# A change to a kernel

A Trainium2 kernel in raw Bass. Each change is traced through the code before it is run; then its result is given, and at the end why.

## The inputs

From the reference program:

~~~python
kernel_name = 'mk_conv_preact_d2_conv_nhwc768_r2_3e757d'
~~~

The reference program's inputs, by name, type and shape:

~~~text
x: float32 [4, 32, 32, 384]
L0_conv_in_proj_w: float32 [384, 384]
L0_conv_conv_w: float32 [192, 1, 3, 3]
L0_conv_conv_b: float32 [192]
L0_conv_x_proj_w: float32 [4, 56, 192]
L0_conv_dt_projs_w: float32 [4, 192, 24]
L0_conv_dt_projs_b: float32 [4, 192]
L0_conv_A_logs: float32 [768, 16]
L0_conv_Ds: float32 [768]
L0_conv_out_norm_g: float32 [192]
L0_conv_out_norm_b: float32 [192]
L0_conv_out_proj_w: float32 [384, 192]
L1_conv_router_w: float32 [4, 384]
L1_conv_router_b: float32 [4]
L1_conv_fc1_w: float32 [4, 96, 384]
L1_conv_fc1_b: float32 [4, 96]
L1_conv_fc2_w: float32 [4, 384, 96]
L1_conv_fc2_b: float32 [4, 384]
~~~

## The kernel

This version passes the check below. Parts that the changes do not touch are left out, as marked.

~~~python
from contextlib import ExitStack
import concourse.bass as bass
from concourse import mybir
F32 = mybir.dt.float32
BF16 = mybir.dt.bfloat16
ALU = mybir.AluOpType
ACT = mybir.ActivationFunctionType
AX_X = mybir.AxisListType.X
P = 128
BATCH = 4
HW = 32
L = HW * HW
C = 384
NC = C // P
GN_GROUPS = 32
DI = 192
HALF = DI - P
N = 16
R = 24
DIRS = 4
KIND = 3
PAIRS = BATCH // 2
TT = L // P
PAD = HW + 2
EXPERTS = 4
HID = 96
BANK = 512
PIECES = 3
PR = 32
KEPT = ("wout", "gam", "bet", "wr", "rb", "w1", "b1", "w2", "b2", "spread", "eyeb")
UNIT = N
GROUP = 2 * UNIT
PROJ = 4
GROUPS = PAIRS * 2 * KIND
RING = 4
CROW_RING = 8
HC_RING = 8
LAG = 5
AHEAD = 2
C_AHEAD = 3
PREP = 3
LN2 = 0.693147
LOG_MAX = 80.0
def need(eng, semaphore, value):
    if isinstance(value, int) and value <= 0:
        return
    eng.wait_ge(semaphore, value)
def neighbours(chunk):
    assert C // GN_GROUPS <= P
    return [c for c in range(NC) if abs(c - chunk) <= 1]
def halves():
    return [slice(q * BANK, (q + 1) * BANK) for q in range(L // BANK)]
def load_unit(sp, d, unit, shared, s, rows):
    bc_row, kind, dts_row, par_row, u_row = rows
    for dst, src, arrived in (
        (unit["dtr"][:, s], d["dts_flat"][bass.ds(dts_row, 1)], "dt_loads"),
        (unit["wdt"][:, s], d["wdt"][bass.ds(par_row, 1)], "dt_loads"),
        (unit["par"][:, s], d["par"][bass.ds(par_row, 1)], "dt_loads"),
        (unit["u"][:, s], d["u_flat"][bass.ds(u_row, 1)], "loads"),
        (unit["bc"][:, s, 0], d["bc_flat"][bass.ds(bc_row, 1)], "loads"),
        (unit["bc"][:, s, 1], d["bc_flat"][bass.ds(bc_row + 1, 1)], "loads"),
        (unit["pick"][:, s], d["pick"][bass.ds(kind, 1)], "loads"),
    ):
        sp.dma_start(dst, src.rearrange("a p l -> p (a l)")).then_inc(shared[arrived][s], 16)
def rows_of(g, s):
    po, kind = g // KIND, g % KIND
    k = po % 2 + 2 * s
    return (po * 2 + s) * 2, kind, po * 2 + s, k * KIND + kind, g
def unit_buffers(keep):
    area = keep["area"]
    return dict(
        u=area[:, 0:2],
        dtr=area[0:2 * PR, 2:4],
        bc=area[0:PIECES * PR, 4:6].bitcast(BF16).rearrange("p s (m l) -> p s m l", m=2),
        pick=area[0:PIECES * PR, 6:8].bitcast(BF16),
        wdt=keep["wdt"], par=keep["par"],
    )
def head(nc, d, keep, keep_from, shared):
    with ExitStack() as ctx:
        def sb(name, shape, dt=F32):
            return ctx.enter_context(nc.sbuf_tensor("h_" + name, shape, dt))
        def sem(name):
            return ctx.enter_context(nc.semaphore("h_" + name))
        eye, gavg = keep["eye"], keep["gavg"]
        win = sb("win", [P, NC, C])
        wx = sb("wx", [P, 4, P])
        conv_p = sb("conv_p", [P, KIND, 10])
        xin = [keep["area"][:, KIND * i:KIND * (i + 1)].rearrange("p a l -> p (a l)").rearrange("p (t c) -> p t c", c=C)
               for i in range(2)]
        xt = sb("xt", [P, 2, NC, L])
        xn = sb("xn", [P, 2, NC, L])
        xpad = sb("xpad", [P, KIND, PAD, PAD])
        acc = sb("acc", [P, KIND, L])
        xc = sb("xc", [P, KIND, L])
        xct = sb("xct", [P, KIND, L])
        zt = sb("zt", [P, TT, 2 * DI])
        hi = sb("hi", [2 * PR, 2, L], BF16)
        mid = sb("mid", [2 * PR, 2, L], BF16)
        lo = sb("lo", [2 * PR, 2, L], BF16)
        rest = sb("rest", [2 * PR, L])
        dts = sb("dts", [P, 2, L])
        st = sb("st", [P, NC, 2, 6])
        mv = sb("mv", [P, BATCH, NC, 2])
        gmean = sb("gmean", [P, BATCH, NC])
        dev = sb("dev", [P, BATCH, NC])
        chan_var = sb("chan_var", [P, BATCH, NC])
        rstd = sb("rstd", [P, BATCH, NC])
        std = sb("std", [P, BATCH, NC])
        eps = sb("eps", [P, 1])
        big = [ctx.enter_context(nc.psum_tensor(f"h_big{i}", [P, L], F32)) for i in range(2)]
        pz = [ctx.enter_context(nc.psum_tensor(f"h_pz{i}", [P, BANK], F32)) for i in range(2)]
        pst = ctx.enter_context(nc.psum_tensor("h_pst", [P, BANK], F32))
        weights_in = {name: sem(f"{name}_in") for name in ("eye", "gavg", "win", "conv_p", "wx")}
        x_in = [sem(f"x_in{b}") for b in range(BATCH)]
        xt_out = [sem(f"xt_out{b}") for b in range(BATCH)]
        borders = sem("borders")
        turned = sem("turned")
        xt_ready = sem("xt_ready")
        chan_stats = sem("chan_stats")
        mean_sums = sem("mean_sums")
        var_stats = sem("var_stats")
        var_sums = sem("var_sums")
        std_ready = sem("std_ready")
        xn_ready = sem("xn_ready")
        xh_done = sem("xh_done")
        xpad_ready = sem("xpad_ready")
        z_done = sem("z_done")
        z_ready = sem("z_ready")
        z_out = sem("z_out")
        convolved = [sem(f"convolved{kind}") for kind in range(KIND)]
        xc_ready = sem("xc_ready")
        xct_ready = sem("xct_ready")
        u_out = sem("u_out")
        xd_done = sem("xd_done")
        hi_ready = sem("hi_ready")
        rest_ready = sem("rest_ready")
        mid_ready = sem("mid_ready")
        lo_ready = sem("lo_ready")
        bc_out = [sem(f"bc_out{i}") for i in range(2)]
        U_STORED = 16 * 2 * KIND
        block = ctx.enter_context(nc.Block())
        def xd(pair, k):
            return pair * PROJ + k
        def use_t(b, c):
            return b * NC + c if b < 3 else b * NC + c + KIND
        def use_x(pair, kind):
            return 3 * NC + kind if pair == 0 else BATCH * NC + KIND + kind
        def use_p(pair, k):
            return BATCH * NC + PAIRS * KIND + xd(pair, k)
        emptied = {}
        for b in range(BATCH):
            for c in range(NC):
                emptied[use_t(b, c)] = (xt_ready, b * NC + c + 1)
        for pair in range(PAIRS):
            for kind in range(KIND):
                emptied[use_x(pair, kind)] = (xpad_ready, pair * KIND + kind + 1)
            for k in range(PROJ):
                emptied[use_p(pair, k)] = (mid_ready, xd(pair, k) + 1)
        @block.sync
        def _(sp):
            def store_z(pair):
                sp.wait_ge(z_ready, TT * (pair + 1))
                sp.dma_start(d["sz"][pair], zt[:]).then_inc(z_out, 16)
            def weights(**tiles):
                for name, t in tiles.items():
                    sp.dma_start(t[:], d[name]).then_inc(weights_in[name], 16)
            weights(eye=eye)
            for b in range(BATCH):
                if b >= 2:
                    sp.wait_ge(turned, NC * (b - 1))
                sp.dma_start(xin[b % 2], d["x"][b].rearrange("(t p) c -> p t c", p=P)).then_inc(x_in[b], 16)
                if b == 0:
                    weights(gavg=gavg)
                if b == 1:
                    weights(win=win, conv_p=conv_p, wx=wx)
            for b in range(BATCH):
                sp.wait_ge(xt_ready, NC * (b + 1))
                sp.dma_start(d["xt"][b].rearrange("c p l -> p c l"), xt[:, b % 2]).then_inc(xt_out[b], 16)
                if b == 1:
                    for name, src in keep_from.items():
                        sp.dma_start(keep[name][:], src).then_inc(shared["kept_in"], 16)
            for pair in range(PAIRS):
                if pair:
                    sp.wait_ge(turned, NC * BATCH)
                    sp.wait_ge(u_out, U_STORED)
                    for i in range(2):
                        sp.wait_ge(bc_out[i], 16 * 4 * PROJ // 2)
                    load_unit(sp, d, unit_buffers(keep), shared, 0, rows_of(0, 0))
                store_z(pair)
                for o, (t, ready) in enumerate(((xc, xc_ready), (xct, xct_ready))):
                    for kind in range(KIND):
                        sp.wait_ge(ready, pair * KIND + kind + 1)
                        sp.dma_start(d["u"][pair, o, kind], t[:, kind]).then_inc(u_out, 16)
                for k in range(PROJ):
                    i, o, m = xd(pair, k), k // 2, k % 2
                    sp.wait_ge(lo_ready, i + 1)
                    for piece, t in enumerate((hi, mid, lo)):
                        at = piece * PR + m * N
                        sp.dma_start(d["bc"][pair, o, :, at:at + N], t[:, i % 2]).then_inc(bc_out[i % 2], 16)
                    sp.dma_start(d["dts"][pair, o, :, m * PR:(m + 1) * PR], dts[2 * PR:P, i % 2]).then_inc(bc_out[i % 2], 16)
            for b in range(BATCH):
                sp.wait_ge(xt_out[b], 16)
            sp.wait_ge(z_out, 16 * PAIRS)
            sp.wait_ge(u_out, U_STORED * PAIRS)
            for i in range(2):
                sp.wait_ge(bc_out[i], 16 * 4 * PAIRS * PROJ // 2)
        @block.tensor
        def _(pe):
            pe.wait_ge(weights_in["eye"], 16)
            def big_for(use):
                if use >= 2:
                    pe.wait_ge(*emptied[use - 2])
                return big[use % 2]
            def transposes(b):
                pe.wait_ge(x_in[b], 16)
                for c in range(NC):
                    buf = big_for(use_t(b, c))
                    for t in range(TT):
                        mm = pe.transpose(buf[:, t * P:(t + 1) * P], xin[b % 2][:, t, c * P:(c + 1) * P], eye[:])
                    mm.then_inc(turned, 1)
            def averages(b, step):
                if b == 0:
                    pe.wait_ge(weights_in["gavg"], 16)
                if step == 0:
                    pe.wait_ge(chan_stats, b + 1)
                    if b == 3:
                        pe.wait_ge(var_stats, b)
                    else:
                        need(pe, std_ready, b)
                else:
                    pe.wait_ge(var_stats, b + 1 if b < 2 else BATCH)
                for co in range(NC):
                    near = neighbours(co)
                    for ci in near:
                        rhs = mv[:, b, ci, 0:1] if step == 0 else chan_var[:, b, ci:ci + 1]
                        col = (b * 2 + step) * NC + co
                        mm = pe.matmul(pst[:, col:col + 1], gavg[:, ci * NC + co], rhs,
                                       start=(ci == near[0]), stop=(ci == near[-1]))
                mm.then_inc((mean_sums, var_sums)[step], 1)
            def in_proj_x(pair):
                pe.wait_ge(xn_ready, 2 * (pair + 1))
                pe.wait_ge(weights_in["win"], 16)
                for kind in range(KIND):
                    buf = big_for(use_x(pair, kind))
                    for q in halves():
                        if kind < 2:
                            for c in range(NC):
                                mm = pe.matmul(buf[:, q], win[:, c, 0:P], xn[:, kind, c, q], start=(c == 0), stop=(c == NC - 1))
                        else:
                            for b in range(2):
                                for c in range(NC):
                                    mm = pe.matmul(buf[b * HALF:(b + 1) * HALF, q], win[:, c, P:DI], xn[:, b, c, q],
                                                   start=(c == 0), stop=(c == NC - 1))
                    mm.then_inc(xh_done, 1)
            def in_proj_z(pair, tiles):
                for t in tiles:
                    i = pair * TT + t
                    need(pe, z_ready, i - 1)
                    for b in range(2):
                        for c in range(NC):
                            mm = pe.matmul(pz[i % 2][:, b * DI:(b + 1) * DI], xn[:, b, c, t * P:(t + 1) * P], win[:, c, DI:C],
                                           start=(c == 0), stop=(c == NC - 1))
                    mm.then_inc(z_done, 1)
            def x_proj(pair, tiles):
                for k in tiles:
                    o, b = k // 2, k % 2
                    src = xct if o else xc
                    pe.wait_ge(xct_ready if o else xc_ready, KIND * (pair + 1))
                    pe.wait_ge(weights_in["wx"], 16)
                    buf = big_for(use_p(pair, k))
                    rest_rows = slice(b * HALF, (b + 1) * HALF)
                    for q in halves():
                        pe.matmul(buf[:, q], wx[:, 2 * o], src[:, b, q], start=True, stop=False)
                        mm = pe.matmul(buf[:, q], wx[rest_rows, 2 * o + 1], src[rest_rows, 2, q], start=False, stop=True)
                    mm.then_inc(xd_done, 1)
            transposes(0)
            transposes(1)
            for b in range(2):
                averages(b, 0)
                averages(b, 1)
            transposes(2)
            in_proj_x(0)
            transposes(3)
            in_proj_z(0, range(0, 1))
            averages(2, 0)
            in_proj_z(0, range(1, 2))
            averages(3, 0)
            in_proj_z(0, range(2, 4))
            averages(2, 1)
            averages(3, 1)
            in_proj_z(0, range(4, TT))
            in_proj_x(1)
            x_proj(0, range(0, 2))
            in_proj_z(1, range(0, 4))
            x_proj(0, range(2, PROJ))
            in_proj_z(1, range(4, TT))
            x_proj(1, range(PROJ))
        @block.scalar
        def _(act):
            def copy_xt(b):
                for c in range(NC):
                    act.wait_ge(turned, b * NC + c + 1)
                    if b >= 2:
                        act.wait_ge(xt_out[b - 2], 16)
                        act.wait_ge(xn_ready, b - 1)
                    nc.scalar.copy(xt[:, b % 2, c], big[use_t(b, c) % 2][:]).then_inc(xt_ready, 1)
            def root(b):
                act.wait_ge(var_sums, b + 1 if b < 2 else BATCH)
                nc.scalar.activation(std[:, b], pst[:, (b * 2 + 1) * NC:(b * 2 + 2) * NC], ACT.Sqrt,
                                     bias=eps[:]).then_inc(std_ready, 1)
            def fill_xpad(pair, kinds):
                act.wait_ge(borders, 1)
                for kind in kinds:
                    act.wait_ge(xh_done, pair * KIND + kind + 1)
                    need(act, convolved[kind], pair * 9)
                    nc.scalar.copy(xpad[:, kind, 1:HW + 1, 1:HW + 1],
                                   big[use_x(pair, kind) % 2][:].rearrange("p (h w) -> p h w", h=HW)).then_inc(xpad_ready, 1)
            def silu_z(pair, tiles):
                for t in tiles:
                    i = pair * TT + t
                    act.wait_ge(z_done, i + 1)
                    need(act, z_out, 16 * pair)
                    nc.scalar.activation(zt[:, t], pz[i % 2][:, 0:2 * DI], ACT.Silu).then_inc(z_ready, 1)
            def silu_conv(pair, kind):
                act.wait_ge(weights_in["conv_p"], 16)
                act.wait_ge(convolved[kind], (pair + 1) * 9)
                need(act, u_out, U_STORED * pair)
                need(act, xct_ready, KIND * pair)
                need(act, xd_done, PROJ * pair)
                nc.scalar.activation(xc[:, kind], acc[:, kind], ACT.Silu, bias=conv_p[:, kind, 9:10]).then_inc(xc_ready, 1)
            def split(pair, k):
                i = xd(pair, k)
                src = big[use_p(pair, k) % 2]
                act.wait_ge(xd_done, i + 1)
                need(act, bc_out[i % 2], 16 * 4 * (i // 2))
                nc.scalar.copy(hi[:, i % 2], src[0:2 * PR, :]).then_inc(hi_ready, 1)
                nc.scalar.copy(dts[2 * PR:P, i % 2], src[2 * PR:P, :])
                act.wait_ge(rest_ready, i + 1)
                nc.scalar.copy(mid[:, i % 2], rest[:]).then_inc(mid_ready, 1)
            copy_xt(0)
            copy_xt(1)
            root(0)
            root(1)
            copy_xt(2)
            fill_xpad(0, range(KIND))
            copy_xt(3)
            silu_z(0, range(0, 4))
            silu_conv(0, 0)
            silu_z(0, range(4, 6))
            root(2)
            root(3)
            silu_z(0, range(6, TT))
            silu_conv(0, 1)
            fill_xpad(1, range(2))
            silu_conv(0, 2)
            fill_xpad(1, range(2, KIND))
            split(0, 0)
            split(0, 1)
            silu_z(1, range(0, 4))
            split(0, 2)
            split(0, 3)
            silu_conv(1, 0)
            silu_z(1, range(4, 6))
            silu_conv(1, 1)
            silu_conv(1, 2)
            silu_z(1, range(6, TT))
            for k in range(PROJ):
                split(1, k)
        def lowest(eng, tt, i):
            eng.wait_ge(mid_ready, i + 1)
            tt(lo[:, i % 2], rest[:], mid[:, i % 2], ALU.subtract).then_inc(lo_ready, 1)
        def convolve(eng, pair, kind, taps=range(9)):
            eng.wait_ge(weights_in["conv_p"], 16)
            eng.wait_ge(xpad_ready, pair * KIND + kind + 1)
            need(eng, xc_ready, (KIND * (pair - 1) + kind + 1) if pair else 0)
            out = acc[:, kind].rearrange("p (h w) -> p h w", h=HW)
            for tap in taps:
                view = xpad[:, kind, tap // 3:tap // 3 + HW, tap % 3:tap % 3 + HW]
                w = conv_p[:, kind, tap:tap + 1]
                if tap == 0:
                    eng.tensor_scalar(out, view, w, None, ALU.mult).then_inc(convolved[kind], 1)
                else:
                    eng.wait_ge(convolved[kind], pair * 9 + tap)
                    eng.scalar_tensor_tensor(out, view, w, out, ALU.mult, ALU.add).then_inc(convolved[kind], 1)
        @block.vector
        def _(dve):
            chain = ctx.enter_context(nc.semaphore("h_chain"))
            links = [0]
            def link(ins):
                links[0] += 1
                ins.then_inc(chain, 1)
                dve.wait_ge(chain, links[0])
            link(nc.vector.memset(eps[:], 1e-5))
            def channel_stats(b):
                for c in range(NC):
                    dve.wait_ge(xt_ready, b * NC + c + 1)
                    for h, q in enumerate(halves()):
                        last = nc.vector.bn_stats(st[:, c, h], xt[:, b % 2, c, q])
                    link(last)
                    last = nc.vector.bn_aggr(mv[:, b, c], st[:, c].rearrange("p a s -> p (a s)"))
                last.then_inc(chan_stats, 1)
            def about_group(b):
                dve.wait_ge(chan_stats, b + 1)
                dve.wait_ge(mean_sums, b + 1)
                link(nc.vector.tensor_copy(gmean[:, b], pst[:, b * 2 * NC:(b * 2 + 1) * NC]))
                link(nc.vector.tensor_tensor(dev[:, b], mv[:, b, :, 0], gmean[:, b], ALU.subtract))
                link(nc.vector.tensor_tensor(dev[:, b], dev[:, b], dev[:, b], ALU.mult))
                nc.vector.tensor_tensor(chan_var[:, b], mv[:, b, :, 1], dev[:, b], ALU.add).then_inc(var_stats, 1)
            def normalise(b):
                dve.wait_ge(std_ready, b + 1)
                link(nc.vector.reciprocal(rstd[:, b], std[:, b]))
                need(dve, z_done, TT * (b // 2))
                for c in range(NC):
                    last = nc.vector.tensor_scalar(xn[:, b % 2, c], xt[:, b % 2, c], gmean[:, b, c:c + 1],
                                                   rstd[:, b, c:c + 1], ALU.subtract, ALU.mult)
                last.then_inc(xn_ready, 1)
            def split(pair, k):
                i = xd(pair, k)
                dve.wait_ge(hi_ready, i + 1)
                need(dve, lo_ready, i)
                nc.vector.tensor_tensor(rest[:], big[use_p(pair, k) % 2][0:2 * PR, :], hi[:, i % 2], ALU.subtract)\
                  .then_inc(rest_ready, 1)
                if pair:
                    lowest(dve, nc.vector.tensor_tensor, i)
            channel_stats(0)
            about_group(0)
            channel_stats(1)
            about_group(1)
            normalise(0)
            normalise(1)
            channel_stats(2)
            convolve(dve, 0, 0)
            channel_stats(3)
            about_group(2)
            about_group(3)
            convolve(dve, 0, 1)
            convolve(dve, 0, 2, range(4))
            normalise(2)
            normalise(3)
            convolve(dve, 0, 2, range(4, 9))
            convolve(dve, 1, 0)
            split(0, 0)
            split(0, 1)
            convolve(dve, 1, 1)
            split(0, 2)
            split(0, 3)
            convolve(dve, 1, 2)
            for k in range(PROJ):
                split(1, k)
        @block.gpsimd
        def _(pool):
            nc.gpsimd.memset(xpad[:], 0.0).then_inc(borders, 1)
            for pair in range(PAIRS):
                for kind in range(KIND):
                    pool.wait_ge(xc_ready, pair * KIND + kind + 1)
                    need(pool, u_out, U_STORED * pair)
                    need(pool, xd_done, PROJ * pair)
                    nc.gpsimd.tensor_copy(xct[:, kind].rearrange("p (w h) -> p h w", w=HW),
                                          xc[:, kind].rearrange("p (h w) -> p h w", h=HW)).then_inc(xct_ready, 1)
                if pair == 0:
                    for k in range(PROJ):
                        lowest(pool, nc.gpsimd.tensor_tensor, k)
def scan(nc, d, keep, ys, shared):
    with ExitStack() as ctx:
        def sb(name, shape, dt=F32):
            return ctx.enter_context(nc.sbuf_tensor("s_" + name, shape, dt))
        def sem(name):
            return ctx.enter_context(nc.semaphore("s_" + name))
        eye = keep["eye"]
        unit_in = unit_buffers(keep)
        bc, pick = unit_in["bc"], unit_in["pick"]
        dtr, wdt, u = unit_in["dtr"], unit_in["wdt"], unit_in["u"]
        par = unit_in["par"]
        amin = sb("amin", [P, 2, N])
        aexp = sb("aexp", [P, 2, N])
        aneg = sb("aneg", [P, 2, N])
        dt_ = sb("dt", [P, 2, L])
        dtu = sb("dtu", [P, 2, L])
        ez, rz, qz = (ys["y1"][:, i] for i in range(3))
        lz = sb("lz", [P, L])
        a = sb("a", [P, RING, L])
        h = sb("h", [P, RING, L])
        hc = sb("hc", [P, HC_RING, L])
        du = sb("du", [P, L])
        crow = sb("crow", [P, CROW_RING, L])
        dsum = sb("dsum", [P, 1])
        yout = ys["yout"]
        pb = ctx.enter_context(nc.psum_tensor("s_pb", [P, 2, L], F32))
        pc = ctx.enter_context(nc.psum_tensor("s_pc", [P, L], F32))
        py = ctx.enter_context(nc.psum_tensor("s_py", [P, L], F32))
        dt_loads, loads, y_stored = shared["dt_loads"], shared["loads"], shared["y_stored"]
        b_row = sem("b_row")
        c_row = sem("c_row")
        crow_ready = sem("crow_ready")
        a_ready = sem("a_ready")
        b_ready = sem("b_ready")
        h_ready = sem("h_ready")
        hc_ready = sem("hc_ready")
        y_added = sem("y_added")
        y_taken = sem("y_taken")
        z_done = sem("z_done")
        z_taken = sem("z_taken")
        e_ready = sem("e_ready")
        l_ready = sem("l_ready")
        q_ready = sem("q_ready")
        s_ready = sem("s_ready")
        s2_ready = sem("s2_ready")
        s3_ready = sem("s3_ready")
        dt_ready = sem("dt_ready")
        dtu_ready = sem("dtu_ready")
        amin_ready = sem("amin_ready")
        aexp_ready = sem("aexp_ready")
        a_neg_ready = sem("a_neg_ready")
        dsum_ready = sem("dsum_ready")
        skip_ready = sem("skip_ready")
        block = ctx.enter_context(nc.Block())
        def groups(eng, body):
            body(0, False)
            with eng.Fori(1, GROUPS - 1) as g:
                body(g, False)
            body(GROUPS - 1, True)
        def prepares(n, s, last):
            return n == PREP and not (last and s == 1)
        def c_steps(j, last):
            s, n = j // UNIT, j % UNIT
            steps = [j + C_AHEAD]
            if not (last and s == 1):
                if n == PREP:
                    steps = []
                elif n in (PREP + 1, PREP + 2):
                    steps = [j + C_AHEAD - 1]
                elif n == PREP + 3:
                    steps = [j + C_AHEAD - 1, j + C_AHEAD]
            return [i for i in steps if not (last and i >= GROUP)]
        def flow(s):
            return slice(None, None, -1) if s else slice(None)
        def add_e(eng, tt, unit):
            eng.wait_ge(s_ready, unit + 1)
            tt(qz, qz, ez, ALU.add).then_inc(s2_ready, 1)
        def times_u(eng, tt, g, unit, s):
            eng.wait_ge(loads[s], (g + 1) * LOADED)
            eng.wait_ge(dt_ready, unit + 1)
            tt(dtu[:, s], dt_[:, s], u[:, s], ALU.mult).then_inc(dtu_ready, 1)
        @block.sync
        def _(sp):
            load_unit(sp, d, unit_in, shared, 1, rows_of(0, 1))
            sp.wait_ge(shared["kept_in"], 16 * len(KEPT))
            with sp.Fori(1, GROUPS) as g:
                rows = [[sp.snap(v) for v in rows_of(g, s)] for s in range(2)]
                last_y = sp.snap(g - 1)
                steps = [sp.snap(g * GROUP - GROUP + (s + 1) * UNIT) for s in range(2)]
                for s in range(2):
                    sp.wait_ge(h_ready, steps[s])
                    sp.wait_ge(c_row, steps[s])
                    if s == 1:
                        sp.wait_ge(skip_ready, g)
                    load_unit(sp, d, unit_in, shared, s, rows[s])
                sp.wait_ge(y_taken, g)
                sp.dma_start(d["y_flat"][bass.ds(last_y, 1)].rearrange("a p l -> p (a l)"), yout[:]).then_inc(y_stored, 16)
            sp.wait_ge(y_stored, 16 * (GROUPS - 1))
            sp.dma_start(ys["y0"][:], d["y_flat"][0:KIND].rearrange("t p l -> p t l")).then_inc(shared["y0_in"], 16)
            sp.wait_ge(dt_ready, 2 * GROUPS)
            sp.dma_start(ys["y1"][:], d["y_flat"][KIND:2 * KIND].rearrange("t p l -> p t l")).then_inc(shared["y1_in"], 16)
            sp.wait_ge(y_taken, GROUPS)
            sp.dma_start(d["y_flat"][bass.ds(GROUPS - 1, 1)].rearrange("a p l -> p (a l)"), yout[:]).then_inc(y_stored, 16)
        DT_LOADED, LOADED = 16 * 3, 16 * 4
        @block.tensor
        def _(pe):
            def dt_product(g, s):
                pe.wait_ge(dt_loads[s], (g + 1) * DT_LOADED)
                for q in halves():
                    mm = pe.matmul(pc[:, q], wdt[:, s], dtr[:, s, q], start=True, stop=True)
                mm.then_inc(z_done, 1)
            def add_y(g, j, between=None):
                step = g * GROUP + j
                n = j % GROUP
                pe.wait_ge(hc_ready, step + 1)
                if n == 0:
                    need(pe, y_taken, g)
                for i, q in enumerate(halves()):
                    if i and between is not None:
                        spread_c(g, between)
                    mm = pe.matmul(py[:, q], eye[:], hc[:, n % HC_RING, q], start=(n == 0), stop=(n == GROUP - 1))
                mm.then_inc(y_added, 1)
            def spread_c(g, j, last=False):
                step = g * GROUP + j
                s, n = j // UNIT % 2, j % UNIT
                if n == 0:
                    pe.wait_ge(loads[s], (g + 1 + j // GROUP) * LOADED)
                need(pe, crow_ready, step)
                if n == PREP + C_AHEAD and not (last and s == 1):
                    pe.wait_ge(z_taken, g * 2 + j // UNIT + 2)
                for q in halves():
                    mm = pe.matmul(pc[:, q], pick[:, s, n * P:(n + 1) * P], bc[:, s, 1, q], start=True, stop=True)
                mm.then_inc(c_row, 1)
# ... lines 596 to 625 left out
        def _(act):
            def take_z(g, s, unit):
                act.wait_ge(z_done, unit + 1)
                act.wait_ge(dt_loads[s], (g + 1) * DT_LOADED)
                need(act, dt_ready, unit)
                nc.scalar.activation(rz, pc[:], ACT.Identity, bias=par[:, s, N:N + 1]).then_inc(z_taken, 1)
            def abs_z(unit):
                act.wait_ge(z_taken, unit + 1)
                nc.scalar.activation(ez, rz, ACT.Abs).then_inc(e_ready, 1)
            def exp_z(unit, s):
                act.wait_ge(e_ready, 2 * unit + 1)
                nc.scalar.activation(ez, ez, ACT.Exp, scale=-1.0).then_inc(e_ready, 1)
                act.wait_ge(amin_ready, unit + 1)
                nc.scalar.activation(aexp[:, s], amin[:, s], ACT.Exp).then_inc(aexp_ready, 1)
            def ln_z(unit):
                act.wait_ge(e_ready, 2 * unit + 2)
                nc.scalar.activation(lz[:], ez, ACT.Ln, bias=1.0).then_inc(l_ready, 1)
            def decay(g, j):
                step = g * GROUP + j
                s, n = j // UNIT % 2, j % UNIT
                if n == 0:
                    act.wait_ge(dt_ready, g * 2 + j // UNIT + 1)
                    act.wait_ge(a_neg_ready, g * 2 + j // UNIT + 1)
                need(act, h_ready, step - RING + 1)
                nc.scalar.activation(a[:, j % RING], dt_[:, s], ACT.Exp, scale=aneg[:, s, n:n + 1]).then_inc(a_ready, 1)
            def take_c(g, j):
                step = g * GROUP + j
                need(act, hc_ready, step - CROW_RING + 1)
                act.wait_ge(c_row, step + 1)
                nc.scalar.copy(crow[:, j % CROW_RING], pc[:]).then_inc(crow_ready, 1)
            def body(g, last):
                for j in range(GROUP):
# ... lines 658 to 684 left out
            groups(act, body)
        @block.vector
        def _(dve):
            def clamp_a(g, s, unit):
                dve.wait_ge(dt_loads[s], (g + 1) * DT_LOADED)
                nc.vector.tensor_scalar(amin[:, s], par[:, s, 0:N], LOG_MAX, None, ALU.min).then_inc(amin_ready, 1)
            def softplus_1(unit):
                dve.wait_ge(e_ready, 2 * unit + 2)
                nc.vector.tensor_scalar(qz, ez, 1.0, -1.0, ALU.add, ALU.add).then_inc(q_ready, 1)
            def softplus_2(unit, s):
                dve.wait_ge(q_ready, unit + 1)
                dve.wait_ge(l_ready, unit + 1)
                nc.vector.tensor_tensor(qz, lz[:], qz, ALU.subtract).then_inc(s_ready, 1)
                dve.wait_ge(aexp_ready, unit + 1)
                nc.vector.tensor_scalar(aneg[:, s], aexp[:, s], -1.0, None, ALU.mult).then_inc(a_neg_ready, 1)
            def softplus_3(unit):
                dve.wait_ge(s2_ready, unit + 1)
                nc.vector.scalar_tensor_tensor(lz[:], ez, LN2, qz, ALU.mult, ALU.max).then_inc(s3_ready, 1)
            def softplus_4(unit, s):
                dve.wait_ge(s3_ready, unit + 1)
                nc.vector.scalar_tensor_tensor(dt_[:, s], rz, 0.0, lz[:], ALU.max, ALU.add).then_inc(dt_ready, 1)
            def take_y(g):
                dve.wait_ge(y_added, g * GROUP + GROUP)
                dve.wait_ge(skip_ready, g + 1)
                need(dve, y_stored, g * 16)
                nc.vector.tensor_tensor(yout[:], du[:], py[:], ALU.add).then_inc(y_taken, 1)
            def skip_part(g):
                dve.wait_ge(loads[1], (g + 1) * LOADED)
                nc.vector.tensor_tensor(dsum[:], par[:, 1, N + 1:N + 2], par[:, 1, N + 2:N + 3], ALU.add).then_inc(dsum_ready, 1)
                dve.wait_ge(dsum_ready, g + 1)
                need(dve, y_taken, g)
                nc.vector.tensor_scalar(du[:], u[:, 1], dsum[:], None, ALU.mult).then_inc(skip_ready, 1)
            def body(g, last):
                for j in range(GROUP):
# ... lines 719 to 726 left out
                    dve.wait_ge(b_row, step + 1)
                    nc.vector.tensor_tensor(pb[:, j % 2], dtu[:, s], pb[:, j % 2], ALU.mult).then_inc(b_ready, 1)
                    dve.wait_ge(b_ready, step + 1)
                    dve.wait_ge(a_ready, step + 1)
                    need(dve, hc_ready, step - RING + 1)
                    f = flow(s)
                    nc.vector.tensor_tensor_scan(h[:, j % RING, f], a[:, j % RING, f], pb[:, j % 2, f], 0.0, ALU.mult, ALU.add)\
                      .then_inc(h_ready, 1)
                    if last and s == 1:
# ... lines 736 to 749 left out
            softplus_2(0, 0)
            add_e(dve, nc.vector.tensor_tensor, 0)
            softplus_3(0)
            softplus_4(0, 0)
            times_u(dve, nc.vector.tensor_tensor, 0, 0, 0)
            groups(dve, body)
            add_orientations(dve, nc.vector.tensor_tensor, ys, shared, 0)
            take_y(GROUPS - 1)
        @block.gpsimd
        def _(pool):
# ... lines 760 to 773 left out
            groups(pool, body)
def add_orientations(eng, tt, ys, shared, pair):
    for kind in range(KIND):
        eng.wait_ge(shared["y0_in"], 16 * (pair + 1))
        eng.wait_ge(shared["y1_in"], 16 * (pair + 1))
        whole = ys["y0"][:, kind].rearrange("p (h w) -> p h w", h=HW)
        tt(whole, whole, ys["y1"][:, kind].rearrange("p (w h) -> p h w", w=HW), ALU.add).then_inc(shared["sum_ready"], 1)
def tail(nc, d, keep, ys, shared):
    with ExitStack() as ctx:
        def sb(name, shape, dt=F32):
            return ctx.enter_context(nc.sbuf_tensor("t_" + name, shape, dt))
        def sem(name):
            return ctx.enter_context(nc.semaphore("t_" + name))
# ... lines 787 to 822 left out
        big = [ctx.enter_context(nc.psum_tensor(f"t_big{i}", [P, L], F32)) for i in range(2)]
        small = [ctx.enter_context(nc.psum_tensor(f"t_small{i}", [P, BANK], F32)) for i in range(3)]
        stat = ctx.enter_context(nc.psum_tensor("t_stat", [P, BANK], F32))
# ... lines 826 to 855 left out
        def stage(b):
            nxt = b + 1 < BATCH
            steps = [("F1", b, 1)]
            steps += [("STA", b + 1)] if nxt else []
            steps += [("CT", b)]
            steps += [("STB", b + 1)] if nxt else []
            steps += [("F1", b, 2), ("SP", b, 0), ("SP", b, 1), ("SP", b, 2)]
            steps += [("LG", b + 1), ("F1", b + 1, 0)] if nxt else []
            steps += [("F2", b, t) for t in range(TT)]
            steps += [("BK", 1, k) for k in range(KIND)] if b == 0 else []
            steps += [("OP", b + 2, c) for c in range(NC)] if b + 2 < BATCH else []
            return steps
# ... lines 868 to 876 left out
        def big_of(*step):
            return big[large.index(step) % 2]
        def small_of(*step):
            return small[little.index(step) % 3]
        def emptied(step):
            kind, b, i = step
            return {"BK": (yg_ready, b * KIND + i + 1), "OP": (x1_ready, b * NC + i + 1),
                    "F1": (gelu_ready, b * NC + i + 1), "SP": (hw_ready, b * NC + i + 1)}[kind]
# ... lines 885 to 908 left out
            def y_to_tokens(pair, t):
                if t == 0:
                    pe.wait_ge(sum_ready, KIND * (pair + 1))
                for kind in range(KIND):
                    mm = pe.transpose(small_of("YT", pair, t)[:, kind * P:(kind + 1) * P], y0[:, kind, t * P:(t + 1) * P], eye[:])
                mm.then_inc(yt_done, 1)
            def gated_back(pair, kind):
                for t in range(TT):
                    if kind == 0:
                        pe.wait_ge(gate_ready, pair * TT + t + 1)
                    mm = pe.transpose(big_of("BK", pair, kind)[:, t * P:(t + 1) * P], gated[:, t, kind], eye[:])
                mm.then_inc(back_done, 1)
            def out_proj(b, c):
                pair, o = b // 2, b % 2
                r = slice(o * HALF, (o + 1) * HALF)
                pe.wait_ge(yg_ready, KIND * (pair + 1))
                for q in halves():
                    buf = big_of("OP", b, c)[:, q]
                    pe.matmul(buf, wout[:, 0, c * P:(c + 1) * P], yg[:, o, q], start=True, stop=False)
                    mm = pe.matmul(buf, wout[r, 1, c * P:(c + 1) * P], yg[r, 2, q], start=False, stop=True)
                mm.then_inc(op_done, 1)
            def average(b, step):
                pe.wait_ge(stats, 2 * b + step + 1)
                need(pe, lg_ready, b)
                for co in range(NC):
                    near = neighbours(co)
                    for ci in near:
                        rhs = mv[:, ci, 0:1] if step == 0 else chan_var[:, ci:ci + 1]
                        col = step * NC + co
                        mm = pe.matmul(stat[:, col:col + 1], gavg[:, ci * NC + co], rhs,
                                       start=(ci == near[0]), stop=(ci == near[-1]))
                mm.then_inc(sums, 1)
            def logits(b):
                pe.wait_ge(xn_ready, b + 1)
                for t in range(TT):
                    for c in range(NC):
                        mm = pe.matmul(stat[:, 64 + t * EXPERTS:64 + (t + 1) * EXPERTS], xn[:, b % 2, c, t * P:(t + 1) * P], wr[:, c],
                                       start=(c == 0), stop=(c == NC - 1))
                mm.then_inc(lg_done, 1)
            def first_layer(b, j):
                for q in halves():
                    for c in range(NC):
                        mm = pe.matmul(big_of("F1", b, j)[:, q], w1[:, c, j * P:(j + 1) * P], xn[:, b % 2, c, q],
                                       start=(c == 0), stop=(c == NC - 1))
                mm.then_inc(f1_done, 1)
            def turn_weights(b):
                pe.wait_ge(comb_ready, b + 1)
                buf = small_of("CT", b)[:].bitcast(BF16)
                for t in range(TT):
                    mm = pe.transpose(buf[0:PIECES * PR, t * P:(t + 1) * P], parts[:, t].rearrange("p a r -> p (a r)"), eyeb[:])
                mm.then_inc(ct_done, 1)
            def spread_weights(b, j):
                pe.wait_ge(small_taken, little.index(("CT", b)) + 1)
                for q in halves():
                    mm = pe.matmul(big_of("SP", b, j)[:, q], spread[:, j * P:(j + 1) * P], combt[0:PR, q], start=True, stop=True)
                mm.then_inc(sp_done, 1)
# ... lines 965 to 987 left out
        def _(act):
            def take_yt(pair):
                for t in range(TT):
                    act.wait_ge(yt_done, pair * TT + t + 1)
                    need(act, gate_ready, TT * pair)
                    src = small_of("YT", pair, t)
                    nc.scalar.copy(yt[:, t, :, 0:P], src[:, 0:2 * P].rearrange("p (b c) -> p b c", b=2))
                    nc.scalar.copy(yt[:, t, :, P:DI], src[:, 2 * P:3 * P].rearrange("p (b c) -> p b c", b=2)).then_inc(small_taken, 1)
            def root_ln(pair):
                act.wait_ge(ln_stat, pair + 1)
                nc.scalar.activation(ln_r[:], ln_mv[:, :, :, 1], ACT.Sqrt, bias=eps[:]).then_inc(ln_std, 1)
            def take_back(pair):
                need(act, op_done, 2 * NC * pair)
                for kind in range(KIND):
                    act.wait_ge(back_done, pair * KIND + kind + 1)
                    nc.scalar.copy(yg[:, kind], big_of("BK", pair, kind)[:]).then_inc(yg_ready, 1)
            def root(b):
                act.wait_ge(sums, 2 * b + 2)
                nc.scalar.activation(std[:], stat[:, NC:2 * NC], ACT.Sqrt, bias=eps[:]).then_inc(std_ready, 1)
            def exp_logits(b):
                act.wait_ge(lg_ready, b + 1)
                nc.scalar.activation(ex[:], pr[:], ACT.Exp).then_inc(ex_ready, 1)
            def gelu(b, j):
                act.wait_ge(f1_done, NC * b + j + 1)
                if j == 0:
                    need(act, f2_done, TT * b)
                    act.wait_ge(x1_ready, 2 * NC)
                nc.scalar.activation(hid[:, j], big_of("F1", b, j)[:], ACT.Gelu, bias=b1[:, j:j + 1]).then_inc(gelu_ready, 1)
            def take_weights(b):
                act.wait_ge(ct_done, b + 1)
                nc.scalar.copy(combt[:], small_of("CT", b)[0:PIECES * PR].bitcast(BF16)).then_inc(small_taken, 1)
            def take_out(b, tiles):
                for t in tiles:
                    i = b * TT + t
                    act.wait_ge(f2_done, i + 1)
                    need(act, out_stored[i % 4], 16 * (i // 4))
                    nc.scalar.copy(out[:, i % 4], small_of("F2", b, t)[:, 0:C]).then_inc(small_taken, 1)
            take_yt(0)
            root_ln(0)
# ... lines 1027 to 1050 left out
        def _(pool):
            def gate(pair):
                pool.wait_ge(sz_in, 16 * (pair + 1))
                need(pool, back_done, KIND * pair)
                for t in range(TT):
                    pool.wait_ge(yln, pair * TT + t + 1)
                    nc.gpsimd.tensor_tensor(gated[:, t, 0:2], yt[:, t, :, 0:P], sz[:, t, :, 0:P], ALU.mult)
                    nc.gpsimd.tensor_tensor(gated[:, t, 2].rearrange("p (b c) -> p b c", b=2), yt[:, t, :, P:DI], sz[:, t, :, P:DI],
                                            ALU.mult).then_inc(gate_ready, 1)
            gate(0)
            add_orientations(pool, nc.gpsimd.tensor_tensor, ys, shared, 1)
            gate(1)
        @block.vector
        def _(dve):
            chain = ctx.enter_context(nc.semaphore("t_chain"))
            links = [0]
            def link(ins):
                links[0] += 1
                ins.then_inc(chain, 1)
                dve.wait_ge(chain, links[0])
            V = nc.vector
            def ln_stats(pair):
                for t in range(TT):
                    dve.wait_ge(small_taken, little.index(("YT", pair, t)) + 1)
                    for b in range(2):
                        last = V.bn_stats(ln_st[:, t, b], yt[:, t, b])
                link(last)
                for t in range(TT):
                    for b in range(2):
                        last = V.bn_aggr(ln_mv[:, t, b], ln_st[:, t, b])
                last.then_inc(ln_stat, 1)
            def ln_apply(pair):
                dve.wait_ge(ln_stat, pair + 1)
                for part in range(2):
                    tiles = range(part * TT // 2, (part + 1) * TT // 2)
                    for t in tiles:
                        for b in range(2):
                            last = V.scalar_tensor_tensor(yt[:, t, b], yt[:, t, b], ln_mv[:, t, b, 0:1], gam[:], ALU.subtract, ALU.mult)
                    link(last)
                    if part == 0:
# ... lines 1091 to 1096 left out
            def residual(b, c):
                dve.wait_ge(xt_in[b], 16)
                need(dve, f2_done, TT * (b - 1))
                dve.wait_ge(op_done, NC * b + c + 1)
                V.tensor_tensor(x1[:, b % 2, c], xt[b == 1][:, c], big_of("OP", b, c)[:], ALU.add).then_inc(x1_ready, 1)
                dve.wait_ge(x1_ready, NC * b + c + 1)
                for h, q in enumerate(halves()):
                    last = V.bn_stats(st[:, c, h], x1[:, b % 2, c, q])
                link(last)
                last = V.bn_aggr(mv[:, c], st[:, c].rearrange("p a s -> p (a s)"))
                if c == NC - 1:
                    last.then_inc(stats, 1)
            def group_means(b):
                dve.wait_ge(stats, 2 * b + 1)
                dve.wait_ge(sums, 2 * b + 1)
                link(V.tensor_copy(gmean[:], stat[:, 0:NC]))
                link(V.tensor_tensor(dev[:], mv[:, :, 0], gmean[:], ALU.subtract))
                link(V.tensor_tensor(dev[:], dev[:], dev[:], ALU.mult))
                V.tensor_tensor(chan_var[:], mv[:, :, 1], dev[:], ALU.add).then_inc(stats, 1)
            def normalise(b):
                dve.wait_ge(std_ready, b + 1)
                link(V.reciprocal(rstd[:], std[:]))
                need(dve, f1_done, NC * (b - 1))
                for c in range(NC):
                    last = V.tensor_scalar(xn[:, b % 2, c], x1[:, b % 2, c], gmean[:, c:c + 1], rstd[:, c:c + 1], ALU.subtract, ALU.mult)
                last.then_inc(xn_ready, 1)
            def route(b):
                def wide(x):
                    return x.unsqueeze(2).broadcast_to([P, TT, EXPERTS])
                dve.wait_ge(lg_done, b + 1)
                lg = stat[:, 64:64 + TT * EXPERTS].rearrange("p (t e) -> p t e", e=EXPERTS)
                link(V.tensor_tensor(pr[:], lg, rb[:].unsqueeze(1).broadcast_to([P, TT, EXPERTS]), ALU.add))
                link(V.tensor_reduce(red[:], pr[:], AX_X, ALU.max))
                V.tensor_tensor(pr[:], pr[:], wide(red[:]), ALU.subtract).then_inc(lg_ready, 1)
                dve.wait_ge(ex_ready, b + 1)
                link(V.tensor_reduce(red[:], ex[:], AX_X, ALU.add))
# ... lines 1133 to 1135 left out
                for gap in range(1, EXPERTS):
                    m = EXPERTS - gap
                    link(V.tensor_tensor(ge[:, :, 0:m], pr[:, :, 0:m], pr[:, :, gap:EXPERTS], ALU.is_ge))
                    link(V.tensor_tensor(rank[:, :, gap:EXPERTS], rank[:, :, gap:EXPERTS], ge[:, :, 0:m], ALU.add))
                    link(V.tensor_tensor(rank[:, :, 0:m], rank[:, :, 0:m], ge[:, :, 0:m], ALU.subtract))
                    link(V.tensor_scalar(rank[:, :, 0:m], rank[:, :, 0:m], 1.0, None, ALU.add))
                link(V.tensor_scalar(rank[:], rank[:], 1.5, None, ALU.is_lt))
# ... lines 1143 to 1149 left out
                link(V.tensor_copy(parts[:, :, 0, 0:E4], comb[:]))
                link(V.tensor_tensor(left[:], comb[:], parts[:, :, 0, 0:E4], ALU.subtract))
                link(V.tensor_copy(parts[:, :, 0, E4:2 * E4], left[:]))
                link(V.tensor_tensor(parts[:, :, 0, 2 * E4:3 * E4], left[:], parts[:, :, 0, E4:2 * E4], ALU.subtract))
                V.tensor_copy(parts[:, :, 1, 0:3 * E4], parts[:, :, 0, 0:3 * E4])
                V.tensor_copy(parts[:, :, 2, 0:3 * E4], parts[:, :, 0, 0:3 * E4]).then_inc(comb_ready, 1)
            def weigh(b, j):
                dve.wait_ge(gelu_ready, NC * b + j + 1)
                dve.wait_ge(sp_done, NC * b + j + 1)
                V.tensor_tensor(hid[:, j], hid[:, j], big_of("SP", b, j)[:], ALU.mult).then_inc(hw_ready, 1)
            def split_b2():
                V.tensor_copy(b2_hi[:], b2[:]).then_inc(b2_ready, 1)
                dve.wait_ge(b2_ready, 1)
                V.tensor_tensor(b2_rest[:], b2[:], b2_hi[:], ALU.subtract).then_inc(b2_ready, 1)
                dve.wait_ge(b2_ready, 2)
                V.tensor_copy(b2_mid[:], b2_rest[:]).then_inc(b2_ready, 1)
                dve.wait_ge(b2_ready, 3)
                V.tensor_tensor(b2_parts[:], b2_rest[:], b2_mid[:], ALU.subtract).then_inc(b2_ready, 1)
                dve.wait_ge(b2_ready, 4)
                V.tensor_copy(b2_parts[0:PR], b2_hi[0:PR])
                V.tensor_copy(b2_parts[PR:2 * PR], b2_mid[PR:2 * PR]).then_inc(b2_ready, 1)
# ... lines 1171 to 1197 left out
def kept(nc, ctx, d):
    def sb(name, shape, dt=F32):
        return ctx.enter_context(nc.sbuf_tensor("k_" + name, shape, dt))
# ... lines 1201 to 1214 left out
def bass_vision_mamba_moe(nc, x, eye, win, wx, gavg, conv_p, pick, wdt, par, wout, ln_g, ln_b, wr, rb, w1, b1, w2, b2, spread, eyeb, out):
    def scratch(name, shape, dt=F32):
        return nc.dram_tensor("scratch_" + name, shape, dt, kind="Internal").ap()
# ... lines 1218 to 1229 left out
    with ExitStack() as ctx:
        keep, keep_from = kept(nc, ctx, d)
        def sem(name):
            return ctx.enter_context(nc.semaphore(name))
# ... lines 1234 to 1241 left out
        def sb(name, shape):
            return ctx.enter_context(nc.sbuf_tensor("y_" + name, shape, F32))
# ... lines 1244 to 1246 left out
def lay_out(np, a):
# ... lines 1248 to 1253 left out
    def by_kind(w):
        w = np.moveaxis(w, -1, 0)
        return np.stack([w[0:P], w[0:P], np.concatenate([w[P:], w[P:]])])
# ... lines 1257 to 1303 left out
    b2[:, 0:PIECES * EXPERTS] = np.tile(a["L1_conv_fc2_b"], (PIECES, 1))
# ... lines 1305 to 1307 left out
    spread[0:PIECES * EXPERTS] = np.tile(np.arange(EXPERTS)[:, None] == e[None, :], (PIECES, 1))
# ... lines 1309 to 1311 left out
_INS = ["x", "eye", "win", "wx", "gavg", "conv_p", "pick", "wdt", "par", "wout", "ln_g", "ln_b", "wr", "rb", "w1", "b1", "w2",
        "b2", "spread", "eyeb"]
def kernel(**inputs):
# ... lines 1315 to 1323 left out
    for name in _INS:
        a = _np.ascontiguousarray(laid[name])
        arrays[f"in_{name}_dram"] = a
        args.append(nc.dram_tensor(f"in_{name}_dram", a.shape, _mybir.dt.from_np(a.dtype), kind="ExternalInput").ap())
    args.append(nc.dram_tensor("out_0_dram", (BATCH, HW, HW, C), F32, kind="ExternalOutput").ap())
# ... lines 1329 to 1332 left out
~~~

## The check

Each version is built for the chip and then run in the instruction-level simulator with its race detector on. The run must end, and the outputs must be finite and agree with the reference within bounds. A version can fail by a data race, a semaphore race, a deadlock, NaN or inf, wrong values, a read of memory that it has not written, or a refusal by the build. The simulator fills memory that was never written with NaN and refuses most reads of bytes that still belong to an earlier tile.

## Change 1, to the kernel above

~~~diff
--- before.py
+++ after.py
@@ -97,7 +97,7 @@
         hi = sb("hi", [2 * PR, 2, L], BF16)
         mid = sb("mid", [2 * PR, 2, L], BF16)
         lo = sb("lo", [2 * PR, 2, L], BF16)
-        rest = sb("rest", [2 * PR, L])
+        rest = sb("rest", [2 * PR, 2, L])
         dts = sb("dts", [P, 2, L])
         st = sb("st", [P, NC, 2, 6])
         mv = sb("mv", [P, BATCH, NC, 2])
@@ -336,7 +336,7 @@
                 nc.scalar.copy(hi[:, i % 2], src[0:2 * PR, :]).then_inc(hi_ready, 1)
                 nc.scalar.copy(dts[2 * PR:P, i % 2], src[2 * PR:P, :])
                 act.wait_ge(rest_ready, i + 1)
-                nc.scalar.copy(mid[:, i % 2], rest[:]).then_inc(mid_ready, 1)
+                nc.scalar.copy(mid[:, i % 2], rest[:, i % 2]).then_inc(mid_ready, 1)
             copy_xt(0)
             copy_xt(1)
             root(0)
@@ -368,7 +368,7 @@
                 split(1, k)
         def lowest(eng, tt, i):
             eng.wait_ge(mid_ready, i + 1)
-            tt(lo[:, i % 2], rest[:], mid[:, i % 2], ALU.subtract).then_inc(lo_ready, 1)
+            tt(lo[:, i % 2], rest[:, i % 2], mid[:, i % 2], ALU.subtract).then_inc(lo_ready, 1)
         def convolve(eng, pair, kind, taps=range(9)):
             eng.wait_ge(weights_in["conv_p"], 16)
             eng.wait_ge(xpad_ready, pair * KIND + kind + 1)
@@ -417,8 +417,8 @@
             def split(pair, k):
                 i = xd(pair, k)
                 dve.wait_ge(hi_ready, i + 1)
-                need(dve, lo_ready, i)
-                nc.vector.tensor_tensor(rest[:], big[use_p(pair, k) % 2][0:2 * PR, :], hi[:, i % 2], ALU.subtract)\
+                need(dve, lo_ready, i - 1)
+                nc.vector.tensor_tensor(rest[:, i % 2], big[use_p(pair, k) % 2][0:2 * PR, :], hi[:, i % 2], ALU.subtract)\
                   .then_inc(rest_ready, 1)
                 if pair:
                     lowest(dve, nc.vector.tensor_tensor, i)
~~~

### Trace

1. Hunks in order.
- `rest` grows from `[2 * PR, L]` to `[2 * PR, 2, L]` float32, 4096 more bytes per partition.
- ACT `split` reads `rest[:, i % 2]` for `mid`.
- `lowest` (run by Pool for i = 0..3, by DVE for i = 4..7) reads `rest[:, i % 2]`.
- DVE `split` waits `need(dve, lo_ready, i - 1)` instead of `i`, and writes `rest[:, i % 2]`.

2. Space and legality. The visible head tensors come to about 145 KiB with the growth. The bodies of `kept` and `bass_vision_mamba_moe` are partly left out, so no total can be formed. Each new operand is `[64, 1024]` float32 in SBUF at partition 0, the same shape as before. Each slot is written by DVE under the same index before ACT waits `rest_ready, i + 1`, so no unwritten slot is read.

3. Does ACT read the right slot? For i = 0 DVE writes slot 0, `rest_ready` becomes 1, ACT waits 1 and reads slot 0. For i = 3 both use slot 1 at `rest_ready` 4; for i = 7 slot 1 at 8. The indices agree throughout.

4. Is a slot overwritten while still read, within pair 0? At i = 2 DVE waits `lo_ready` 1, so Pool's `lowest` for i = 0 has read slot 0; it had itself waited `mid_ready` 1, so ACT's read is over too. At i = 3 the wait is 2, covering slot 1 of i = 1. With only Pool incrementing, the count identifies the instruction.

5. The other rings. ACT `split` for i waits `bc_out[i % 2]` at `16 * 4 * (i // 2)` before writing `hi`, and later `mid`. Those stores follow `sp.wait_ge(lo_ready, i + 1)`, hence `lo`, `mid` and `hi` of i - 2 are free provided that this count still means what it did.

6. That proviso concerns the handover of `lo_ready`. Pool supplies the increments 1..4 from `for k in range(PROJ): lowest(pool, ...)`; DVE supplies 5..8 through `if pair: lowest(dve, ...)`. Formerly DVE waited `lo_ready` 4 at i = 4, so all Pool increments preceded the first DVE one. Now it waits 3. Question: does anything else put Pool's `lowest(3)` before DVE's `lowest(4)`?

7. Candidates, each by its wait:
- DVE `lowest(4)` waits `mid_ready` 5, an ACT increment. ACT's `mid` for i = 3 precedes it, but Pool only starts `lowest(3)` upon `mid_ready` 4; starting is not finishing.
- ACT `split(1, 0)` waits `bc_out[0]` at 128: stores of i = 0 and 2, reaching `lo_ready` 3 only.
- `xd_done` 5: PE's `x_proj(1, 0)` waits `xc_ready` 6 and `emptied` of use - 2, which is `mid_ready` 3.
- `silu_conv(1, kind)` waits `u_out` 96, `xct_ready` 3, `xd_done` 4. The six u stores are issued on SP before the bc loop, and Pool's xct copies of pair 0 precede its `lowest` calls.
- `silu_z(1, ...)` waits `z_out` 16, the first z store.
- DVE `convolve(dve, 1, 2)` waits `xpad_ready` 6 and `xc_ready` 3.
None passes through Pool's fourth increment.

8. Consequence. With `lo_ready` at 3, Pool's `lowest(3)` and DVE's `lowest(4)` may both be outstanding. SP's `sp.wait_ge(lo_ready, i + 1)` at i = 3 waits for 4, and either increment can meet it. If DVE's comes first, SP stores `lo[:, 1]` while Pool is still writing it. Likewise DVE `split` at i = 5 waits 4 and rewrites `rest[:, 1]`, which Pool's `lowest(3)` may still read. The Trainium skill's overview states that engines run in parallel and synchronize only through semaphores, so DVE and Pool queues give no order between them.

9. Would real timing hide it? Between i = 3 and i = 4 ACT runs the second pair's `silu_conv` calls and eight `silu_z` tiles, so Pool normally finishes far earlier. Values would then be right, but the order is not enforced by a wait. No cycle appears either: every wait was only loosened, so deadlock is unlikely.

10. Weighing. Slot reuse is sound inside pair 0, and shapes are sound. The fault is the shared counter at the pair boundary: two unordered engines increment `lo_ready`, and SP's wait for 4 can be met by either. The derived data races on `lo[:, 1]` and `rest[:, 1]` require that same ambiguity, so they rank behind it. Wrong values are improbable given the timing. The forecast is a semaphore race on `lo_ready`.

Verdict before the run: it fails with a semaphore race (chance of passing: 10 in 100).

### Result

The version failed with a semaphore race.

~~~text
SemaphoreRace: DVE (I-1011) increments semaphore 146:h_lo_ready from 4 to 5 and is not ordered after SP (I-112)'s wait for it >= 4, which can be met by Pool (I-1043) (incremented it to 4) and also by this update: on hardware the wait may pass after either.
~~~

## Trying a fix

Steps 6 to 8 found it. DVE I-1011 is `lowest(4)`, taking `lo_ready` from 4 to 5; Pool I-1043 is `lowest(3)`, and SP I-112 waits for 4. DVE must see count 4 before its first increment, at `i == PROJ` only.

~~~diff
--- before.py
+++ after.py
@@ -418,5 +418,5 @@
                 i = xd(pair, k)
                 dve.wait_ge(hi_ready, i + 1)
-                need(dve, lo_ready, i - 1)
+                need(dve, lo_ready, i if i == PROJ else i - 1)
                 nc.vector.tensor_tensor(rest[:, i % 2], big[use_p(pair, k) % 2][0:2 * PR, :], hi[:, i % 2], ALU.subtract)\
                   .then_inc(rest_ready, 1)
~~~

At i = 4 DVE now waits for all four Pool increments, so its own are ordered after those SP's wait counted. That also frees `rest[:, 1]` before i = 5. Other indices keep the two-slot distance, and later increments come from DVE alone in queue order. The wait at 4 existed originally, so no new cycle arises, and no space is added. The remaining risk is a report on successive DVE increments that no longer have a `lo_ready` wait for the previous one between them. Chance of passing: 90 in 100.

The patched version passed the check.

The pass confirms the cure: the handover is ordered again, and the feared report on successive DVE increments did not appear. The patched version was not run on a chip. "DVE must see count 4" is too strong: a wait for 4 in ACT before its `mid` copy for i = 4 would order it too. Given up is DVE's write of `rest[:, 0]` at i = 4 beside Pool's `lowest(3)`; a wait inside `if pair:`, before `lowest`, would keep it.

## Why change 1 failed

For a wait for at least a count, an increment that it did not count is safe when ordered after the wait, or after the increments that it counted; otherwise, where the wait can also be met by it, it races. Before the change `need(dve, lo_ready, i)` gave the second order at the handover. A chip could be harmed: the Trainium skill's architecture page says engines run in parallel and synchronize only through semaphores, so SP could store `lo[:, 1]` before Pool finishes (not run).

The trace in hindsight. The forecast was right, for the right cause; steps 6 to 8 decide the case and hold. Step 9 is false in "eight `silu_z` tiles": between `split(0, 3)` and `split(1, 0)` ACT runs `range(4, 6)` and `range(6, TT)`, four tiles; the first four come before `split(0, 2)`. Its "Pool normally finishes far earlier" is a timing guess. Step 2's space doubt is settled: the build accepted the kernel. The derived faults of step 8, on `lo[:, 1]` and `rest[:, 1]`, are absent from the patched version, where DVE waits for 4 at i = 4.

To carry over. When a wait on a semaphore is loosened by one for a second buffer slot, check whether its increments pass from one engine to another, and whether the old wait was what ordered the first engine's last increment before the second's first.
